# A change to a kernel

A Trainium2 kernel in Tile for eight cores. Each change is traced through the code before it is run; then its result is given, and at the end why.

## The inputs

From the reference program:

~~~python
kernel_name = 'mk_seq_preln_d1_jaxref_r8_45c972'
~~~

The reference program's inputs, by name, type and shape, before any split over the cores:

~~~text
L0_attn_x: bfloat16 [32, 256, 128]
L0_attn_Wq: bfloat16 [4, 128, 128]
L0_attn_bq: bfloat16 [4, 128]
L0_attn_Wk: bfloat16 [4, 128, 128]
L0_attn_bk: bfloat16 [4, 128]
L0_attn_Wv: bfloat16 [4, 128, 128]
L0_attn_bv: bfloat16 [4, 128]
L0_attn_Wo: bfloat16 [4, 128, 128]
L0_attn_bo: bfloat16 [4, 128]
L0_attn_u_bias: bfloat16 [4, 16, 8]
L0_attn_W1: bfloat16 [4, 512, 128]
L0_attn_b1: bfloat16 [4, 512]
L0_attn_W2: bfloat16 [4, 128, 512]
L0_attn_b2: bfloat16 [4, 128]
L0_attn_ln1_w: bfloat16 [4, 128]
L0_attn_ln1_b: bfloat16 [4, 128]
L0_attn_ln2_w: bfloat16 [4, 128]
L0_attn_ln2_b: bfloat16 [4, 128]
L0_ffn_router_w: bfloat16 [16, 128]
L0_ffn_correction_bias: bfloat16 [16]
L0_ffn_gate_w: bfloat16 [16, 128, 32]
L0_ffn_up_w: bfloat16 [16, 128, 32]
L0_ffn_down_w: bfloat16 [16, 32, 128]
L0_ffn_shared_gate_w: bfloat16 [256, 128]
L0_ffn_shared_up_w: bfloat16 [256, 128]
L0_ffn_shared_down_w: bfloat16 [128, 256]
~~~

## The kernel

This version passes the check below.

~~~python
import numpy as np
import concourse.bass as bass
from concourse import mybir
F32 = mybir.dt.float32
BF16 = mybir.dt.bfloat16
ALU = mybir.AluOpType
ACTF = mybir.ActivationFunctionType
PSUM = bass.MemoryType.PSUM
ENG = mybir.EngineType
NB = 4
NL = 4
S = 256
NH = 16
SC = 8 ** -0.5
def input_shard_spec():
    return {"L0_attn_x": (("core_a", "core_b", "hbm"), None, None)}
def _tables():
    pos = np.arange(S, dtype=np.float64)
    w = 1.0 / 10000.0 ** (np.arange(0, 8, 2, dtype=np.float64) / 8)
    sn = np.sin(pos[None, :] * w[:, None])
    cs = np.cos(pos[None, :] * w[:, None])
    shift = np.where(pos < 1, 0.0, np.where(pos < 4, 10.0, np.where(pos < 8, 25.0, np.where(
        pos < 16, 40.0, np.where(pos < 64, 50.0, 68.0)))))
    tq = np.zeros((128, S), np.float32)
    tk = np.zeros((128, 4, S), np.float32)
    for j in range(4):
        o = 32 * j
        tq[o:o + 8] = SC
        tq[o + 8:o + 12] = sn * SC
        tq[o + 12:o + 16] = cs * SC
        tq[o + 16:o + 20] = sn * SC
        tq[o + 20:o + 24] = cs * SC
        tq[o + 24] = -shift
        tk[o + 8:o + 12, j] = cs
        tk[o + 12:o + 16, j] = cs
        tk[o + 16:o + 20, j] = sn
        tk[o + 20:o + 24, j] = -sn
        tk[o + 24, j] = 1.0
    return tq, tk
class Op:
    __slots__ = ("eng", "dur", "fn", "deps", "prio", "pool", "tile", "users", "start", "end", "idx", "seq", "rel", "due")
LAT = {"PE": 190, "DVE": 120, "ACT": 210, "POOL": 110, "SP": 2300}
WINDOW = 0.0
CHW = 512
PE_MASKS = (10, 11)
V_ENG = "DVE"
PAIRS = ((0, 1), (2, 3))
class Graph:
    def __init__(self, bufs):
        self.ops = []
        self.bufs = bufs
        self.act_seq = []
    def op(self, eng, dur, fn, deps=(), prio=0.0, pool=None, uses=(), seq=None, rel=0.0):
        o = Op()
        o.due = None
        o.eng, o.dur, o.fn, o.prio, o.pool, o.seq = eng, dur, fn, prio, pool, seq
        o.deps = [d for d in list(deps) + list(uses) if d is not None]
        o.users = [o]
        o.rel = rel
        o.tile = None
        o.start = o.end = None
        o.idx = len(self.ops)
        for u in uses:
            u.users.append(o)
        self.ops.append(o)
        return o
    def schedule(self):
        free = {e: 0.0 for e in ("PE", "DVE", "ACT", "POOL", "SP")}
        hist = {p: [] for p in self.bufs}
        todo = {e: [o for o in self.ops if o.eng == e] for e in free}
        order = []
        left = len(self.ops)
        si = 0
        table = None
        pos = {k: i for i, k in enumerate(self.act_seq)}
        for o in self.ops:
            o.due = pos[o.seq[0]] if o.eng == "ACT" and o.seq is not None else 1000
        for o in reversed(self.ops):
            for d in o.deps:
                d.due = min(d.due, o.due)
        chunks = [(k, i) for k in self.act_seq if k[0] == "e" for i in range(6144 // CHW)]
        turn = chunks[:1]
        ci = 0
        while left:
            best = None
            for e, lst in todo.items():
                cands = []
                for o in lst:
                    if e == "ACT":
                        if o.seq is not None and (si >= len(self.act_seq) or o.seq[0] != self.act_seq[si]):
                            continue
                    elif o.seq is not None:
                        kind, n = o.seq
                        ps = pos[n[0]]
                        if ps > si + (1 if kind == "e" else 0) or (kind == "e" and turn[0] != n):
                            continue
                    t = free[e] + (1283 if e == "ACT" and o.seq is not None and o.seq[1] not in ("*", table) else 0)
                    t = max(t, o.rel)
                    ok = True
                    for d in o.deps:
                        if d.end is None:
                            ok = False
                            break
                        t = max(t, d.end + (55 if d.eng == e == "DVE" else 0 if d.eng == e else LAT[d.eng]))
                    if not ok:
                        continue
                    if o.pool is not None:
                        h = hist[o.pool]
                        n = self.bufs[o.pool]
                        if len(h) >= n:
                            for u in h[-n].users:
                                if u.end is None:
                                    ok = False
                                    break
                                t = max(t, u.end + (0 if u.eng == e else LAT[u.eng]))
                        if not ok:
                            continue
                    cands.append((t, o.due, o.prio, o.idx, o))
                if cands:
                    lim = min(c[0] for c in cands) + WINDOW
                    c = min((c for c in cands if c[0] <= lim), key=lambda c: c[1:4])
                    if best is None or c[0] < best[0]:
                        best = c
            assert best is not None, "schedule is stuck"
            t, o = best[0], best[-1]
            dur = o.dur
            if o.eng == "ACT" and o.seq is not None:
                table = table if o.seq[1] == "*" else o.seq[1]
                if o.seq[2]:
                    si += 1
            elif o.seq is not None and o.eng == "PE" and o.seq[0] == "e":
                ci += 1
                turn = chunks[ci:ci + 1]
            o.start = t
            o.end = t + dur
            free[o.eng] = o.end
            if o.pool is not None:
                hist[o.pool].append(o)
            todo[o.eng].remove(o)
            order.append(o)
            left -= 1
        self.order = order
        return order
    def emit(self):
        for o in self.schedule():
            o.fn(o)
def kernel(tc, ins, outs):
    nc = tc.nc
    out = outs[0]
    npbf = mybir.dt.np(BF16) if hasattr(mybir.dt, "np") else None
    import ml_dtypes
    npbf = ml_dtypes.bfloat16
    A = lambda n: ins["L0_attn_" + n]
    M = lambda n: ins["L0_ffn_" + n]
    tq_np, tk_np = _tables()
    tq_d = nc.inline_tensor(tq_np, name="tblq")
    tk_d = nc.inline_tensor(tk_np.reshape(128, 4 * S).astype(npbf), name="tblk")
    idb_d = nc.inline_tensor(np.eye(128).astype(npbf), name="identb")
    kk = np.arange(128)
    mn_d = nc.inline_tensor(np.where(kk[:, None] > kk[None, :], -1.0e30, 0.0).astype(npbf), name="mneg")
    idf_d = nc.inline_tensor(np.eye(16).astype(np.float32), name="identf")
    sel_np = np.zeros((128, 8, 128), np.float32)
    for i in range(8):
        sel_np[i, i, :] = 1.0
    sel_d = nc.inline_tensor(sel_np.reshape(128, 1024).astype(npbf), name="selrows")
    se_np = np.zeros((16, 512), np.float32)
    for e in range(16):
        se_np[e, 32 * e:32 * e + 32] = 1.0
    se_d = nc.inline_tensor(se_np.astype(npbf), name="selexp")
    import contextlib
    with contextlib.ExitStack() as ctx:
        P = lambda name, bufs, **k: ctx.enter_context(tc.tile_pool(name=name, bufs=bufs, **k))
        cst = P("cst", 1)
        sb = P("sb", 2)
        sbs = P("sbs", 4)
        pps = P("pps", 6144 // CHW)
        ps_s = P("ps_s", 2048 // CHW, space=PSUM)
        ps_c = P("ps_c", 1, space=PSUM)
        ps_m = P("ps_m", 3, space=PSUM)
        def mtile():
            return ps_m.tile([128, 512], F32, name="mt", tag="mt")
        xin = cst.tile([128, NB, 2, 128], BF16, name="xin")
        nc.sync.dma_start(out=xin[:].rearrange("p b k c -> p (b k) c"), in_=A("x")[:, :, :].rearrange("b (k p) c -> p (b k) c", p=128))
        idb = cst.tile([128, 128], BF16, name="idb")
        nc.sync.dma_start(out=idb[:], in_=idb_d[:, :])
        R1 = cst.tile([36, 128], BF16, name="R1")
        for i, n in enumerate(("ln1_w", "ln1_b", "ln2_w", "ln2_b", "bv")):
            nc.scalar.dma_start(out=R1[4 * i:4 * i + 4, :], in_=A(n)[:, :])
        nc.scalar.dma_start(out=R1[20:36, :], in_=A("b1")[:, :].rearrange("l (k p) -> (l k) p", p=128))
        bqr = cst.tile([16, 32], BF16, name="bqr")
        nc.scalar.dma_start(out=bqr[:], in_=A("bq")[:, :].rearrange("l (g r) -> (l g) r", g=4))
        ubr = cst.tile([16, 32], BF16, name="ubr")
        nc.scalar.dma_start(out=ubr[:], in_=A("u_bias")[:, :, :].rearrange("l (g j) d -> (l g) (j d)", g=4))
        idf = cst.tile([16, 16], F32, name="idf")
        nc.scalar.dma_start(out=idf[:], in_=idf_d[:, :])
        wraw = {}
        for n in ("Wk", "Wq", "Wv", "Wo"):
            wraw[n] = cst.tile([128, NL, 128], BF16, name="raw" + n)
            nc.sync.dma_start(out=wraw[n][:], in_=A(n)[:, :, :].rearrange("l o i -> o l i"))
        tq = cst.tile([128, S], F32, name="tq")
        nc.scalar.dma_start(out=tq[:], in_=tq_d[:, :])
        KM = [cst.tile([128, NH, S], BF16, name=f"KM{b}") for b in range(NB)]
        def load_km(b, eng):
            eng.dma_start(out=KM[b][:].rearrange("p (g j) t -> p g (j t)", g=4),
                          in_=tk_d[:, :].unsqueeze(1).broadcast_to([128, 4, 4 * S]))
        load_km(0, nc.sync)
        load_km(1, nc.scalar)
        wraw["W1"] = cst.tile([128, NL, 4, 128], BF16, name="rawW1")
        nc.scalar.dma_start(out=wraw["W1"][:], in_=A("W1")[:, :, :].rearrange("l (k p) i -> p l k i", p=128))
        wraw["W2"] = cst.tile([128, NL, 512], BF16, name="rawW2")
        nc.scalar.dma_start(out=wraw["W2"][:], in_=A("W2")[:, :, :].rearrange("l o i -> o l i"))
        load_km(2, nc.scalar)
        mneg = cst.tile([128, 128], BF16, name="mneg")
        nc.scalar.dma_start(out=mneg[:], in_=mn_d[:, :])
        brow = cst.tile([128, 128], BF16, name="brow")
        nc.vector.memset(brow[:], 0.0)
        nc.scalar.dma_start(out=brow[0:4, :], in_=A("bo")[:, :])
        nc.scalar.dma_start(out=brow[4:8, :], in_=A("b2")[:, :])
        sel = cst.tile([128, 8, 128], BF16, name="sel")
        nc.scalar.dma_start(out=sel[:], in_=sel_d[:, :].rearrange("p (i t) -> p i t", i=8))
        load_km(3, nc.scalar)
        gw = cst.tile([128, 16, 32], BF16, name="gw")
        uw = cst.tile([128, 16, 32], BF16, name="uw")
        dw = cst.tile([128, 6, 128], BF16, name="dw")
        rwr = cst.tile([16, 128], BF16, name="rwr")
        sgr = cst.tile([128, 2, 128], BF16, name="sgr")
        sur = cst.tile([128, 2, 128], BF16, name="sur")
        sdr = cst.tile([128, 256], BF16, name="sdr")
        selx = cst.tile([16, 512], BF16, name="selx")
        cbias = cst.tile([128, 16], BF16, name="cbias")
        def load_moe():
            nc.sync.dma_start(out=gw[:], in_=M("gate_w")[:, :, :].rearrange("e c h -> c e h"))
            nc.sync.dma_start(out=uw[:], in_=M("up_w")[:, :, :].rearrange("e c h -> c e h"))
            nc.sync.dma_start(out=dw[:, 0:4, :], in_=M("down_w")[:, :, :].rearrange("(k e) h c -> (e h) k c", k=4))
            nc.sync.dma_start(out=rwr[:], in_=M("router_w")[:, :])
            nc.sync.dma_start(out=sgr[:], in_=M("shared_gate_w")[:, :].rearrange("(k p) c -> p k c", p=128))
            nc.sync.dma_start(out=sur[:], in_=M("shared_up_w")[:, :].rearrange("(k p) c -> p k c", p=128))
            nc.sync.dma_start(out=sdr[:], in_=M("shared_down_w")[:, :])
            nc.sync.dma_start(out=selx[:], in_=se_d[:, :])
            nc.sync.dma_start(out=cbias[:], in_=M("correction_bias")[:].rearrange("(o e) -> o e", o=1).broadcast_to([128, 16]))
        mhalf = cst.tile([128, 2], F32, name="mhalf")
        nc.gpsimd.memset(mhalf[:], -0.5)
        V = cst.tile([128, 36], F32, name="V")
        VB = cst.tile([128, 4], BF16, name="VB")
        vec = lambda i, l: V[:, 4 * i + l:4 * i + l + 1]
        vb1 = lambda l, k: V[:, 20 + 4 * l + k:21 + 4 * l + k]
        BQ = cst.tile([16, 4, 32], F32, name="BQ")
        nc.vector.memset(BQ[:], 0.0)
        nc.vector.memset(BQ[:, :, 24:25], 1.0)
        VQ = cst.tile([128, 16], F32, name="VQ")
        WQ = [cst.tile([128, 4, 4, 32], BF16, name=f"WQ{l}") for l in range(NL)]
        WK = [cst.tile([128, 4, 4, 32], BF16, name=f"WK{l}") for l in range(NL)]
        WT = [cst.tile([128, 4, 128], BF16, name=f"WT{l}") for l in range(NL)]
        W1T = [cst.tile([128, 4, 128], BF16, name=f"W1T{l}") for l in range(NL)]
        W2T = [cst.tile([128, 4, 128], BF16, name=f"W2T{l}") for l in range(NL)]
        VK = [cst.tile([128, 4], F32, name=f"VK{l}") for l in range(NL)]
        for l in range(NL):
            (nc.gpsimd if l < 2 else nc.vector).memset(WK[l][:], 0.0)
            (nc.gpsimd if l < 2 else nc.vector).memset(WQ[l][:], 0.0)
        G = Graph({"m": 3, "c": 1, "s": 2048 // CHW})
        def talloc(o):
            if o.pool == "m":
                o.tile = ps_m.tile([128, 512], F32, name="mt", tag="mt")
            elif o.pool == "s":
                o.tile = ps_s.tile([128, CHW], F32, name="sp", tag="sp")
            elif o.pool == "c":
                o.tile = ps_c.tile([128, 512], F32, name="cp", tag="cp")
            return o.tile
        READY = {}
        def prep_vec():
            def f1(o):
                nc.tensor.transpose(talloc(o)[:].bitcast(BF16)[:, 0:36], R1[:], idb[0:36, 0:36])
            def f2(o):
                vtb = a.tile[:].bitcast(BF16)
                nc.vector.tensor_copy(V[:], vtb[:, 0:36])
                nc.vector.tensor_copy(VB[:], vtb[:, 4:8])
            a = G.op("PE", 60, f1, prio=-3.0, pool="m", rel=6200.0)
            READY["v"] = G.op("DVE", 180, f2, prio=-3.0, uses=[a])
            def f3(o):
                bq3 = bqr[:].rearrange("p (j d) -> p j d", j=4)
                ub3 = ubr[:].rearrange("p (j d) -> p j d", j=4)
                nc.vector.tensor_copy(BQ[:, :, 0:8], bq3)
                nc.vector.tensor_tensor(out=BQ[:, :, 8:16], in0=bq3, in1=ub3, op=ALU.add)
                nc.vector.tensor_copy(BQ[:, :, 16:20], BQ[:, :, 12:16])
                nc.vector.tensor_copy(BQ[:, :, 20:24], BQ[:, :, 8:12])
            b_ = G.op("DVE", 480, f3, prio=-0.5, rel=7400.0)
            t = G.op("PE", 60, lambda o: nc.tensor.transpose(talloc(o)[:, 0:16], BQ[:].rearrange("p j r -> p (j r)"), idf[:]),
                     deps=[b_], prio=-0.5, pool="m", rel=8200.0)
            READY["vq"] = G.op("DVE", 90, lambda o: nc.vector.tensor_copy(VQ[:], t.tile[:, 0:16]), prio=-0.5, uses=[t])
        def prep_attn(l):
            pr = l * 4 - 2.0
            rel = 4.2e3 if l == 0 else 24e3 + 38e3 * (l - 1)
            def f1(o):
                t = talloc(o)[:].bitcast(BF16)
                for i, n in enumerate(("Wq", "Wk", "Wv", "Wo")):
                    nc.tensor.transpose(t[:, 128 * i:128 * i + 128], wraw[n][:, l, :], idb[:])
            a = G.op("PE", 270, f1, prio=pr, pool="m", rel=rel)
            b_ = G.op("DVE", 600, lambda o: nc.vector.tensor_copy(WT[l][:].rearrange("p a b -> p (a b)"), a.tile[:].bitcast(BF16)[:, 0:512]),
                      prio=pr, uses=[a])
            def f2(o):
                q4 = WT[l][:, 0, :].rearrange("p (g j d) -> p g j d", g=4, j=4)
                for (x0, x1, s0) in ((0, 8, 0), (8, 16, 0), (16, 20, 4), (20, 24, 0)):
                    nc.gpsimd.tensor_copy(WQ[l][:, :, :, x0:x1], q4[:, :, :, s0:s0 + x1 - x0])
            k = G.op("POOL", 230, lambda o: nc.gpsimd.tensor_copy(
                WK[l][:, :, :, 0:8], WT[l][:, 1, :].rearrange("p (g j d) -> p g j d", g=4, j=4)), prio=pr, deps=[b_])
            q = G.op("POOL", 820, f2, prio=pr, deps=[b_])
            def f3(o):
                kb = talloc(o)
                for g in range(4):
                    nc.tensor.matmul(kb[:, g:g + 1], lhsT=WK[l][:, g].rearrange("p j r -> p (j r)"), rhs=VB[:, l:l + 1], start=True, stop=True)
            m = G.op("PE", 110, f3, prio=pr, deps=[k, READY["v"]], pool="m")
            v = G.op("DVE", 70, lambda o: nc.vector.tensor_scalar(out=VK[l][:], in0=m.tile[:, 0:4], scalar1=-1.0, scalar2=None, op0=ALU.mult),
                     prio=pr, uses=[m])
            READY["wt", l], READY["wq", l], READY["wk", l], READY["vk", l] = b_, q, k, v
        def prep_ffn(l):
            pr = l * 4 - 1.0
            rel = 18e3 + 38e3 * l
            def f1(o):
                t = talloc(o)[:].bitcast(BF16)
                for k in range(4):
                    nc.tensor.transpose(t[:, 128 * k:128 * k + 128], wraw["W1"][:, l, k, :], idb[:])
                    nc.tensor.transpose(t[:, 512 + 128 * k:640 + 128 * k], wraw["W2"][:, l, 128 * k:128 * k + 128], idb[:])
            a = G.op("PE", 540, f1, prio=pr, pool="m", rel=rel)
            READY["w1", l] = G.op("DVE", 340, lambda o: nc.vector.tensor_copy(
                W1T[l][:].rearrange("p a b -> p (a b)"), a.tile[:].bitcast(BF16)[:, 0:512]), prio=pr, uses=[a])
            READY["w2", l] = G.op("DVE", 340, lambda o: nc.vector.tensor_copy(
                W2T[l][:].rearrange("p a b -> p (a b)"), a.tile[:].bitcast(BF16)[:, 512:1024]), prio=pr, uses=[a])
        sgT = cst.tile([128, 2, 128], BF16, name="sgT")
        suT = cst.tile([128, 2, 128], BF16, name="suT")
        rwT = cst.tile([128, 16], BF16, name="rwT")
        def prep_moe():
            pr = 13.0
            def f1(o):
                t = talloc(o)[:].bitcast(BF16)
                for k in range(2):
                    nc.tensor.transpose(t[:, 128 * k:128 * k + 128], sgr[:, k, :], idb[:])
                    nc.tensor.transpose(t[:, 256 + 128 * k:384 + 128 * k], sur[:, k, :], idb[:])
                    nc.tensor.transpose(t[:, 512 + 128 * k:640 + 128 * k], sdr[:, 128 * k:128 * k + 128], idb[:])
                nc.tensor.transpose(t[:, 768:784], rwr[:], idb[0:16, 0:16])
            def f2(o):
                t = a.tile[:].bitcast(BF16)
                nc.vector.tensor_copy(sgT[:].rearrange("p a b -> p (a b)"), t[:, 0:256])
                nc.vector.tensor_copy(suT[:].rearrange("p a b -> p (a b)"), t[:, 256:512])
                nc.vector.tensor_copy(dw[:, 4:6, :].rearrange("p a b -> p (a b)"), t[:, 512:768])
                nc.vector.tensor_copy(rwT[:], t[:, 768:784])
            a = G.op("PE", 500, f1, prio=pr, pool="m", rel=130e3)
            READY["moe"] = G.op("DVE", 800, f2, prio=pr, uses=[a])
        h = [cst.tile([128, 2, 128], F32, name=f"h{b}") for b in range(NB)]
        VA = [cst.tile([128, 2, NH, 9], BF16, name=f"VA{b}") for b in range(NB)]
        for b in range(NB):
            nc.gpsimd.memset(VA[b][:, :, :, 8:9], 1.0)
        RL = cst.tile([128, NB * NL, 2 * NH], F32, name="RL")
        z_ = [cst.tile([128, 2, 128], BF16, name=f"z{b}") for b in range(NB)]
        xT_ = [cst.tile([128, S], BF16, name=f"xT{b}") for b in range(NB)]
        fT_ = [cst.tile([128, S], BF16, name=f"fT{b}") for b in range(NB)]
        kc_ = [cst.tile([128, 4, S], BF16, name=f"kc{b}") for b in range(NB)]
        qa_ = [cst.tile([128, 4, S], BF16, name=f"qa{b}") for b in range(NB)]
        hid_ = [cst.tile([128, 4, S], BF16, name=f"hid{b}") for b in range(NB)]
        cx_ = [cst.tile([128, 2, NH, 8], BF16, name=f"cx{b}") for b in range(NB)]
        cT_ = [cst.tile([128, S], BF16, name=f"cT{b}") for b in range(NB)]
        HR = {}
        def layernorm(src, eps, z, dep, pr, rel=0.0):
            st = sbs.tile([128, 2, 6], F32, name="st", tag="st", bufs=8)
            mv = sbs.tile([128, 2, 2], F32, name="mv", tag="mv", bufs=8)
            rs = sbs.tile([128, 2], F32, name="rs", tag="rs", bufs=8)
            def f1(o):
                for k in range(2):
                    nc.vector.bn_stats(st[:, k, :], src[:, k, :])
                for k in range(2):
                    nc.vector.bn_aggr(mv[:, k, :], st[:, k, :])
                nc.vector.tensor_scalar(out=rs[:], in0=mv[:, :, 1], scalar1=eps, scalar2=None, op0=ALU.add)
            def f2(o):
                for k in range(2):
                    nc.vector.tensor_scalar(out=z[:, k, :], in0=src[:, k, :], scalar1=mv[:, k, 0:1],
                                            scalar2=rs[:, k:k + 1], op0=ALU.subtract, op1=ALU.mult)
            a = G.op("DVE", 740, f1, deps=dep, prio=pr, rel=rel)
            p = G.op("POOL", 664, lambda o: nc.gpsimd.tensor_tensor(out=rs[:], in0=rs[:], in1=mhalf[:], op=ALU.pow), deps=[a], prio=pr)
            return G.op("DVE", 512, f2, deps=[p], prio=pr)
        def normT(b, dep, eps, w, bias, dst, pr):
            n = layernorm(h[b], eps, z_[b], dep, pr)
            def f1(o):
                t = talloc(o)[:].bitcast(BF16)
                for k in range(2):
                    nc.tensor.transpose(t[:, 128 * k:128 * k + 128], z_[b][:, k, :], idb[:])
            def f2(o):
                t = a.tile[:].bitcast(BF16)
                if w is None:
                    nc.vector.tensor_copy(dst[:], t[:, 0:256])
                else:
                    nc.vector.tensor_scalar(out=dst[:], in0=t[:, 0:256], scalar1=w, scalar2=bias, op0=ALU.mult, op1=ALU.add)
            a = G.op("PE", 132, f1, deps=[n], prio=pr, pool="m")
            return G.op("DVE", 320, f2, deps=[READY["v"]], uses=[a], prio=pr)
        KD = {}
        QE = {}
        VE = {}
        def pre(b, l):
            pr = 4.0 * l + b + 0.2
            xT, kc, qa = xT_[b], kc_[b], qa_[b]
            x = normT(b, [HR[b]], 1e-6, vec(0, l), vec(1, l), xT, pr)
            def kmm(g2):
                def f1(o):
                    kp = talloc(o)
                    for gg in range(2):
                        nc.tensor.matmul(kp[:, 256 * gg:256 * gg + 256], lhsT=WK[l][:, 2 * g2 + gg].rearrange("p j r -> p (j r)"),
                                         rhs=xT[:], start=True, stop=True)
                a = G.op("PE", 262, f1, deps=[x, READY["wk", l]], prio=pr, pool="m")
                def f2(o):
                    nc.vector.tensor_tensor(out=kc[:, 2 * g2:2 * g2 + 2, :], in0=a.tile[:].rearrange("p (g t) -> p g t", g=2),
                                            in1=VK[l][:, 2 * g2:2 * g2 + 2].unsqueeze(2).broadcast_to([128, 2, S]), op=ALU.add)
                return G.op("DVE", 602, f2, deps=[READY["vk", l]], uses=[a], prio=pr)
            ks = [kmm(0), kmm(1)]
            KP = []
            for g2 in range(2):
                def fc(o, g2=g2):
                    for j in range(2):
                        nc.gpsimd.tensor_copy(KM[b][32 * j:32 * j + 8, 8 * g2 + j:8 * g2 + 8:4, :].bitcast(F32),
                                              kc[32 * j:32 * j + 8, 2 * g2:2 * g2 + 2, :].bitcast(F32))
                KP.append(G.op("POOL", 600, fc, deps=[ks[g2]], prio=pr, rel=(9.5e3 + 3.5e3 * b) if l == 0 else 0.0))
            def fd(o):
                for j in range(2, 4):
                    nc.sync.dma_start(out=KM[b][32 * j:32 * j + 8, j:16:4, :], in_=kc[32 * j:32 * j + 8, :, :])
            kd = G.op("SP", 1100, fd, deps=ks, prio=pr, rel=(9.5e3 + 3.5e3 * b) if l == 0 else 0.0)
            KD[b] = [KP[0], KP[1], kd]
            def qmm(g2):
                def f1(o):
                    qp = talloc(o)
                    for gg in range(2):
                        nc.tensor.matmul(qp[:, 256 * gg:256 * gg + 256], lhsT=WQ[l][:, 2 * g2 + gg].rearrange("p j r -> p (j r)"),
                                         rhs=xT[:], start=True, stop=True)
                a = G.op("PE", 262, f1, deps=[x, READY["wq", l]], prio=pr + 0.02, pool="m")
                def f2(o):
                    for gg in range(2):
                        g = 2 * g2 + gg
                        nc.vector.scalar_tensor_tensor(
                            out=qa[:, g, :], in0=a.tile[:, 256 * gg:256 * gg + 256], scalar=VQ[:, 4 * l + g:4 * l + g + 1],
                            in1=tq[:], op0=ALU.add, op1=ALU.mult)
                return G.op("DVE", 792, f2, deps=[READY["vq"]], uses=[a], prio=pr + 0.02)
            QE[b] = [qmm(0), qmm(1)]
            def fv(o):
                vp = talloc(o)
                for k in range(2):
                    nc.tensor.matmul(vp[:, 128 * k:128 * k + 128], lhsT=xT[:, 128 * k:128 * k + 128],
                                     rhs=WT[l][:, 2, :], start=True, stop=True)
            v = G.op("PE", 132, fv, deps=[x, READY["wt", l]], prio=pr + 0.04, pool="m")
            VE[b] = G.op(V_ENG, 331, lambda o: (nc.vector.tensor_copy if V_ENG == "DVE" else nc.scalar.copy)(
                VA[b][:, :, :, 0:8], v.tile[:, 0:256].rearrange("p (k h d) -> p k h d", k=2, h=NH)), uses=[v], prio=pr + 0.04)
        CP = {}
        def att(b, l):
            pr = 4.0 * l + b + 0.3
            qa = qa_[b]
            cpo = None
            chunks = []
            for kb, g2, j2 in ((0, 0, 0), (0, 1, 0), (1, None, 0), (0, 0, 1), (0, 1, 1), (1, None, 1)):
                if CHW == 1024:
                    chunks.append((kb, g2, j2, [(g, 2 * j2 + j) for g in (range(4) if g2 is None else (2 * g2, 2 * g2 + 1)) for j in range(2)]))
                else:
                    for gh in ((0, 1), (2, 3)) if g2 is None else ((2 * g2,), (2 * g2 + 1,)):
                        chunks.append((kb, gh[0] // 2, j2, [(g, 2 * j2 + j) for g in gh for j in range(2)]))
            for n, (kb, g2, j2, heads) in enumerate(chunks):
                p = pr + 0.01 * n
                last = n == len(chunks) - 1
                pts = [None]
                W = S if kb == 0 else 128
                pem = n in PE_MASKS
                f = CHW / 1024.0
                def fs(o, kb=kb, W=W, heads=heads, pem=pem):
                    sp = talloc(o)
                    for i, (g, j) in enumerate(heads):
                        first_ = i % (512 // W) == 0
                        if pem and first_:
                            nb = 512 // W
                            bank = sp[:, W * i:W * i + 512].rearrange("p (j t) -> p j t", j=nb)
                            nc.tensor.matmul(bank[:, :, 0:128], lhsT=idb[:], rhs=mneg[:].unsqueeze(1).broadcast_to([128, nb, 128]),
                                             start=True, stop=False, skip_group_check=True)
                        nc.tensor.matmul(sp[:, W * i:W * i + W], lhsT=KM[b][:, 4 * g + j, 128 * kb:128 * kb + 128],
                                         rhs=qa[:, g, 128 * kb:256], start=not pem, stop=True, skip_group_check=True)
                kd = [KD[b][0], KD[b][1]] if g2 is None else [KD[b][g2]]
                if j2 == 1:
                    kd = [KD[b][2]]
                s1 = G.op("PE", f * (528 + (528 if kb else 264) * pem), fs, deps=kd + (QE[b] if g2 is None else [QE[b][g2]]), prio=p, pool="s",
                          seq=("e", (("e", b, l), n)))
                def fe(o, s1=s1, pts=pts):
                    pts[0] = pps.tile([128, CHW], BF16, name="pt", tag="pt")
                    nc.scalar.activation(pts[0][:], s1.tile[:], ACTF.Exp)
                e0 = e1 = G.op("ACT", 51 + 0.833 * CHW, fe, uses=[s1], prio=p, seq=(("e", b, l), "e", last))
                def fm(o, pts=pts, n=len(heads)):
                    p3 = pts[0][:].rearrange("p (j t) -> p j t", j=n)[:, :, 0:128]
                    nc.gpsimd.affine_select(out=p3, in_=p3, compare_op=ALU.is_ge, fill=0.0,
                                            base=0, pattern=[[0, n], [1, 128]], channel_multiplier=-1)
                if not pem:
                    e1 = G.op("POOL", 95 + (940 if kb else 470) * f, fm, deps=[e1], prio=p)
                def fp(o, kb=kb, W=W, heads=heads, pts=pts, first=(n == 0)):
                    if first:
                        talloc(o)
                        CP[b] = o.tile
                    c4 = CP[b][:, 0:288].rearrange("p (k h d) -> p k h d", k=2, h=NH)
                    for i, (g, j) in enumerate(heads):
                        hd = 4 * g + j
                        for k in ((1,) if kb else (1, 0)):
                            c0 = W * i + (0 if kb else 128 * k)
                            nc.tensor.matmul(c4[:, k, hd, :], lhsT=pts[0][:, c0:c0 + 128],
                                             rhs=VA[b][:, kb, hd, :], start=first and i == 0 and k == 1, stop=True, skip_group_check=True)
                if cpo is None:
                    cpo = G.op("PE", 216 * f, fp, deps=[e1, VE[b]], prio=p, pool="c")
                    pv = cpo
                else:
                    pv = G.op("PE", 216 * f, fp, deps=[e1, VE[b], pv], uses=[cpo], prio=p)
            return cpo, pv
        def post(b, l, cpo, pv):
            pr = 4.0 * l + b + 0.5
            cx, cT = cx_[b], cT_[b]
            def f1(o):
                c4 = cpo.tile[:, 0:288].rearrange("p (k h d) -> p k h d", k=2, h=NH)
                r = RL[:, l * NB + b, :].rearrange("p (k h) -> p k h", k=2)
                nc.vector.reciprocal(r, c4[:, :, :, 8])
                nc.vector.tensor_tensor(out=cx[:], in0=c4[:, :, :, 0:8], in1=r.unsqueeze(3).broadcast_to([128, 2, NH, 8]), op=ALU.mult)
            a = G.op("DVE", 720, f1, deps=[pv], uses=[cpo], prio=pr)
            def f2(o):
                t = talloc(o)[:].bitcast(BF16)
                for k in range(2):
                    nc.tensor.transpose(t[:, 128 * k:128 * k + 128], cx[:, k].rearrange("p h d -> p (h d)"), idb[:])
            t1 = G.op("PE", 132, f2, deps=[a], prio=pr, pool="m")
            c = G.op("DVE", 260, lambda o: nc.vector.tensor_scalar(
                out=cT[:], in0=t1.tile[:].bitcast(BF16)[:, 0:256], scalar1=vec(4, l), scalar2=None, op0=ALU.add), uses=[t1], prio=pr)
            def f3(o):
                ot = talloc(o)
                for k in range(2):
                    ob = ot[:, 128 * k:128 * k + 128]
                    nc.tensor.matmul(ob, lhsT=sel[:, l, :], rhs=brow[:], start=True, stop=False)
                    nc.tensor.matmul(ob, lhsT=cT[:, 128 * k:128 * k + 128], rhs=WT[l][:, 3, :], start=False, stop=True)
            m = G.op("PE", 264, f3, deps=[c], prio=pr, pool="m")
            HR[b] = G.op("DVE", 335, lambda o: nc.vector.tensor_tensor(
                out=h[b][:].rearrange("p k c -> p (k c)"), in0=m.tile[:, 0:256],
                in1=h[b][:].rearrange("p k c -> p (k c)"), op=ALU.add), uses=[m], prio=pr)
        def ffn(b, l):
            pr = 4.0 * l + b + 0.7
            fT, hid = fT_[b], hid_[b]
            x = normT(b, [HR[b]], 1e-6, vec(2, l), vec(3, l), fT, pr)
            gs = []
            for k2 in range(2):
                def f1(o, k2=k2):
                    f = talloc(o)
                    for kk in range(2):
                        nc.tensor.matmul(f[:, 256 * kk:256 * kk + 256], lhsT=W1T[l][:, 2 * k2 + kk, :], rhs=fT[:], start=True, stop=True)
                a = G.op("PE", 262, f1, deps=[x, READY["w1", l]], prio=pr, pool="m", seq=("g", (("g", b, l), k2)))
                def f2(o, k2=k2, a=a):
                    for kk in range(2):
                        k = 2 * k2 + kk
                        nc.scalar.activation(hid[:, k, :], a.tile[:, 256 * kk:256 * kk + 256], ACTF.Gelu, bias=vb1(l, k))
                gs.append(G.op("ACT", 716, f2, uses=[a], prio=pr, seq=(("g", b, l), "g", k2 == 1)))
            def f3(o):
                ot = talloc(o)
                for t in range(2):
                    ob = ot[:, 128 * t:128 * t + 128]
                    nc.tensor.matmul(ob, lhsT=sel[:, 4 + l, :], rhs=brow[:], start=True, stop=False)
                    if l == NL - 1:
                        nc.tensor.matmul(ob, lhsT=idb[:], rhs=xin[:, b, t, :], start=False, stop=False)
                    for k in range(4):
                        nc.tensor.matmul(ob, lhsT=hid[:, k, 128 * t:128 * t + 128], rhs=W2T[l][:, k, :], start=False, stop=(k == 3))
            m = G.op("PE", 660, f3, deps=gs + [READY["w2", l]], prio=pr, pool="m")
            HR[b] = G.op("DVE", 335, lambda o: nc.vector.tensor_tensor(
                out=h[b][:].rearrange("p k c -> p (k c)"), in0=m.tile[:, 0:256],
                in1=h[b][:].rearrange("p k c -> p (k c)"), op=ALU.add), uses=[m], prio=pr)
        fin = cst.tile([128, NB, 2, 128], BF16, name="fin")
        every = cst.tile([128, 8, NB, 2, 128], BF16, name="every")
        thr = cst.tile([128, 4, 4], F32, name="thr")
        nc.gpsimd.memset(thr[:], 0.0)
        nc.gpsimd.affine_select(out=thr[:], in_=thr[:], compare_op=ALU.is_ge, fill=1.0, base=0,
                                pattern=[[-1, 4], [1, 4]], channel_multiplier=0)
        MX = {}
        def moe_in(b):
            MX[b] = normT(b, [HR[b]], 1e-5, None, None, xT_[b], 16.0 + b)
        def route(pair):
            pr = 16.0 + pair[-1] + 0.1
            nm = pair[0]
            T = lambda n, shp, dt=F32: cst.tile(shp, dt, name=f"{n}{nm}")
            N = 2 * len(pair)
            def f1(o):
                lg = talloc(o)
                for i, b in enumerate(pair):
                    for k in range(2):
                        c = 16 * (2 * i + k)
                        nc.tensor.matmul(lg[:, c:c + 16], lhsT=xT_[b][:, 128 * k:128 * k + 128], rhs=rwT[:], start=True, stop=True)
            lgo = G.op("PE", 120, f1, deps=[MX[b] for b in pair] + [READY["moe"]], prio=pr, pool="m", seq=("t", (("t", nm), 0)))
            sc = T("sc", [128, N, 16])
            th = G.op("ACT", 120, lambda o: nc.scalar.activation(sc[:].rearrange("p k e -> p (k e)"), lgo.tile[:, 0:16 * N], ACTF.Tanh, scale=0.5),
                      uses=[lgo], prio=pr, seq=(("t", nm), "*", True))
            sbi = T("sbi", [128, N, 16])
            hi, lo = T("hi", [128, 4 * N, 2]), T("lo", [128, 4 * N, 2])
            t1, t2, gs = T("t1", [128, 4 * N]), T("t2", [128, 4 * N]), T("gs", [128, N, 4])
            ge, eq = T("ge", [128, N, 4, 4]), T("eq", [128, N, 4, 4])
            rk = T("rk", [128, N, 4])
            mk, mr, m8 = T("mk", [128, N, 16]), T("mr", [128, N, 16]), T("m8", [128, N, 8])
            wsel, ws, cw = T("wsel", [128, N, 16]), T("ws", [128, N]), T("cw", [128, N, 16], BF16)
            V_ = nc.vector
            def r1(o):
                V_.tensor_scalar(out=sc[:], in0=sc[:], scalar1=0.5, scalar2=0.5, op0=ALU.mult, op1=ALU.add)
                V_.tensor_tensor(out=sbi[:], in0=sc[:], in1=cbias[:].unsqueeze(1).broadcast_to([128, N, 16]), op=ALU.add)
                s5 = sbi[:].rearrange("p k (g a c) -> p (k g) a c", g=4, a=2)
                V_.tensor_tensor(out=hi[:], in0=s5[:, :, :, 0], in1=s5[:, :, :, 1], op=ALU.max)
                V_.tensor_tensor(out=lo[:], in0=s5[:, :, :, 0], in1=s5[:, :, :, 1], op=ALU.min)
                V_.tensor_tensor(out=t1[:], in0=hi[:, :, 0], in1=hi[:, :, 1], op=ALU.min)
                V_.tensor_tensor(out=t2[:], in0=lo[:, :, 0], in1=lo[:, :, 1], op=ALU.max)
                V_.tensor_tensor(out=t1[:], in0=t1[:], in1=t2[:], op=ALU.max)
                V_.tensor_tensor(out=t2[:], in0=hi[:, :, 0], in1=hi[:, :, 1], op=ALU.max)
                V_.tensor_tensor(out=gs[:].rearrange("p k g -> p (k g)"), in0=t1[:], in1=t2[:], op=ALU.add)
            def r2(o):
                gj = gs[:].unsqueeze(2).broadcast_to([128, N, 4, 4])
                gi = gs[:].unsqueeze(3).broadcast_to([128, N, 4, 4])
                V_.tensor_tensor(out=ge[:], in0=gj, in1=gi, op=ALU.is_gt)
                V_.tensor_tensor(out=eq[:], in0=gj, in1=gi, op=ALU.is_equal)
                V_.tensor_tensor(out=eq[:], in0=eq[:], in1=thr[:].unsqueeze(1).broadcast_to([128, N, 4, 4]), op=ALU.mult)
                V_.tensor_tensor(out=ge[:], in0=ge[:], in1=eq[:], op=ALU.add)
                V_.tensor_reduce(out=rk[:], in_=ge[:], op=ALU.add, axis=mybir.AxisListType.X)
                V_.tensor_scalar(out=rk[:], in0=rk[:], scalar1=1.5, scalar2=-1.0e30, op0=ALU.is_ge, op1=ALU.mult)
                V_.tensor_tensor(out=mk[:].rearrange("p k (g a) -> p (k g) a", g=4), in0=sbi[:].rearrange("p k (g a) -> p (k g) a", g=4),
                                 in1=rk[:].rearrange("p k g -> p (k g)").unsqueeze(2).broadcast_to([128, 4 * N, 4]), op=ALU.add)
                for k in range(N):
                    V_.max(m8[:, k, :], mk[:, k, :])
                V_.tensor_copy(m8[:, :, 4:8], m8[:, :, 0:1].broadcast_to([128, N, 4]))
                for k in range(N):
                    V_.match_replace(out=mr[:, k, :], in_to_replace=m8[:, k, :], in_values=mk[:, k, :], imm_value=-3.0e38)
            def r3(o):
                V_.tensor_tensor(out=wsel[:], in0=mk[:], in1=mr[:], op=ALU.not_equal)
                V_.tensor_tensor(out=wsel[:], in0=wsel[:], in1=sc[:], op=ALU.mult)
                V_.tensor_reduce(out=ws[:], in_=wsel[:], op=ALU.add, axis=mybir.AxisListType.X)
                V_.tensor_scalar(out=ws[:], in0=ws[:], scalar1=1e-20, scalar2=None, op0=ALU.add)
                V_.reciprocal(ws[:], ws[:])
                V_.tensor_tensor(out=cw[:], in0=wsel[:], in1=ws[:].unsqueeze(2).broadcast_to([128, N, 16]), op=ALU.mult)
            a = G.op("DVE", 1300, r1, deps=[th], prio=pr)
            a = G.op("DVE", 1900, r2, deps=[a], prio=pr)
            a = G.op("DVE", 850, r3, deps=[a], prio=pr)
            cT = cst.tile([16, N, 128], BF16, name=f"cwT{nm}")
            def f3(o):
                t = talloc(o)[:].bitcast(BF16)
                for k in range(N):
                    nc.tensor.transpose(t[0:16, 128 * k:128 * k + 128], cw[:, k, :], idb[:])
            t3 = G.op("PE", 66 * N, f3, deps=[a], prio=pr, pool="m")
            return cT, G.op("DVE", 65 + 133 * N, lambda o: nc.vector.tensor_copy(
                cT[:].rearrange("p k t -> p (k t)"), t3.tile[:].bitcast(BF16)[0:16, 0:128 * N]), uses=[t3], prio=pr)
        def experts(b, i, cT, cdep):
            pr = 16.0 + b + 0.2
            hb = h[b][:].rearrange("p k c -> p (k c)")
            xT = xT_[b]
            hm = cst.tile([128, 6, S], BF16, name=f"hm{b}")
            hs = []
            def wsel_(c, shared, routed):
                if c < 4:
                    return routed[:, 4 * c:4 * c + 4, :].rearrange("p e h -> p (e h)")
                return shared[:, c - 4, :]
            for c2 in (2, 0, 1):
                sg = cst.tile([128, 512], BF16, name=f"sg{b}{c2}")
                hv = hm[:, 2 * c2:2 * c2 + 2, :].rearrange("p a b -> p (a b)")
                def fg(o, c2=c2):
                    t = talloc(o)
                    for i in range(2):
                        nc.tensor.matmul(t[:, 256 * i:256 * i + 256], lhsT=wsel_(2 * c2 + i, sgT, gw), rhs=xT[:], start=True, stop=True)
                def fu(o, c2=c2):
                    t = talloc(o)
                    for i in range(2):
                        nc.tensor.matmul(t[:, 256 * i:256 * i + 256], lhsT=wsel_(2 * c2 + i, suT, uw), rhs=xT[:], start=True, stop=True)
                gp = G.op("PE", 262, fg, deps=[MX[b], READY["moe"]], prio=pr, pool="m", seq=("s", (("s", b), c2)))
                si = G.op("ACT", 480, lambda o, sg=sg, gp=gp: nc.scalar.activation(sg[:], gp.tile[:], ACTF.Silu), uses=[gp], prio=pr,
                          seq=(("s", b), "s", c2 == 1))
                up = G.op("PE", 262, fu, deps=[MX[b], READY["moe"], gp], prio=pr, pool="m")
                hu = G.op("DVE", 600, lambda o, sg=sg, up=up, hv=hv: nc.vector.tensor_tensor(out=hv, in0=up.tile[:], in1=sg[:], op=ALU.mult),
                          deps=[si], uses=[up], prio=pr)
                if c2 < 2:
                    ceb = cst.tile([128, 512], BF16, name=f"ceb{b}{c2}")
                    def fc(o, c2=c2):
                        t = talloc(o)
                        for j in range(2):
                            c = 2 * c2 + j
                            nc.tensor.matmul(t[:, 256 * j:256 * j + 256], lhsT=selx[:, 128 * c:128 * c + 128],
                                             rhs=cT[:, 2 * i:2 * i + 2, :].rearrange("p k t -> p (k t)"), start=True, stop=True)
                    ce = G.op("PE", 262, fc, deps=[cdep], prio=pr, pool="m", seq=("c", (("c", b), c2)))
                    cc = G.op("ACT", 480, lambda o, ce=ce, ceb=ceb: nc.scalar.copy(ceb[:], ce.tile[:]), uses=[ce], prio=pr,
                              seq=(("c", b), "*", c2 == 1))
                    hu = G.op("POOL", 600, lambda o, ceb=ceb, hv=hv: nc.gpsimd.tensor_tensor(out=hv, in0=ceb[:], in1=hv, op=ALU.mult),
                              deps=[hu, cc], prio=pr)
                hs.append(hu)
            def fo(o):
                t = talloc(o)
                for k in range(2):
                    for c in (4, 5, 0, 1, 2, 3):
                        nc.tensor.matmul(t[:, 128 * k:128 * k + 128], lhsT=hm[:, c, 128 * k:128 * k + 128], rhs=dw[:, c, :],
                                         start=(c == 4), stop=(c == 3))
            om = G.op("PE", 790, fo, deps=hs, prio=pr, pool="m")
            G.op("DVE", 335, lambda o: nc.vector.tensor_tensor(
                out=fin[:, b].rearrange("p k c -> p (k c)"), in0=om.tile[:, 0:256], in1=hb, op=ALU.add), uses=[om], prio=pr)
        prep_vec()
        prep_attn(0)
        h0 = [layernorm(xin[:, b], 1e-5, h[b], [], b * 0.25 - 1, rel=3600.0) for b in range(NB)]
        for b in range(NB):
            HR[b] = h0[b]
        prep_ffn(0)
        for b in range(NB):
            pre(b, 0)
        G.op("SP", 4000, lambda o: load_moe(), prio=30.0, rel=60e3)
        for l in range(NL):
            if l + 1 < NL:
                prep_attn(l + 1)
                prep_ffn(l + 1)
            else:
                prep_moe()
            for b in range(NB):
                post(b, l, *att(b, l))
                ffn(b, l)
                if l + 1 < NL:
                    pre(b, l + 1)
        for b in range(NB):
            moe_in(b)
        for pair in PAIRS:
            cT, cd = route(pair)
            for i, b in enumerate(pair):
                experts(b, i, cT, cd)
        seq = []
        for l in range(NL):
            seq += [("e", 0, l), ("e", 1, l)]
            seq += [("g", 0, l), ("e", 2, l), ("e", 3, l), ("g", 1, l), ("g", 2, l), ("g", 3, l)]
        seq += [("t", 0), ("s", 0), ("c", 0), ("s", 1), ("c", 1), ("t", 2), ("s", 2), ("s", 3), ("c", 2), ("c", 3)]
        G.act_seq = seq
        with tc.manual_schedule(engines={ENG.Activation, ENG.PE, ENG.DVE, ENG.Pool, ENG.SP}):
            G.emit()
        with tc.collective(replica_groups=[list(range(8))], shared_outs=[every[:]], sems=1) as cc:
            (recv,) = cc.sems
            cc.remote_dma_broadcast_einops(every[:].rearrange("p r b k c -> p r (b k c)"),
                                           fin[:].rearrange("p b k c -> p (b k c)"), remote_sem=recv, repeat="R p f -> S p R f")
            cc.wait_inc(recv, 16, acquire=[every[:]])
        for r in range(8):
            eng = (nc.sync, nc.scalar)[r % 2]
            eng.dma_start(out=out[4 * r:4 * r + 4].rearrange("b (k p) c -> p b k c", p=128), in_=every[:, r])
~~~

## The check

Each version is built for the chip and then run in the instruction-level simulator with its race detector on. The run must end, and the outputs must be finite and agree with the reference within bounds. A version can fail by a data race, a semaphore race, a deadlock, NaN or inf, wrong values, a read of memory that it has not written, or a refusal by the build. The simulator fills memory that was never written with NaN and refuses most reads of bytes that still belong to an earlier tile. Tile gives a tile its slot at its first write; tiles of one tag take their slots in the order in which the code first writes them, while other ready work may be reordered; a deadlock over slots is found when the kernel is built. The race detector takes semaphore waits and drains, with what follows from them, as order. Queue order serves between TensorE's matmuls and transposes, except in the row-tile case below; on another engine it does not order a compute instruction's write after an earlier compute instruction's read, whatever the distance. It also counts as data races, when nothing orders them, two engines on one PSUM bank and 32-partition quadrant, reads included; two matmuls from different row tiles of one tiling mode into one bank and quadrant; and two Pool instructions in which different Q7 cores both read or both write the same 16 partitions, the cores being counted from each operand's start partition. A wait on an engine's compute instruction covers its earlier compute instructions. Most reads of SBUF or PSUM bytes last written under another tensor's name are refused, padding included.

## Change 1, to the kernel above

~~~diff
--- before.py
+++ after.py
@@ -41,8 +41,8 @@
     __slots__ = ("eng", "dur", "fn", "deps", "prio", "pool", "tile", "users", "start", "end", "idx", "seq", "rel", "due")
 LAT = {"PE": 190, "DVE": 120, "ACT": 210, "POOL": 110, "SP": 2300}
 WINDOW = 0.0
-CHW = 512
-PE_MASKS = (10, 11)
+CHW = 1024
+PE_MASKS = ()
 V_ENG = "DVE"
 PAIRS = ((0, 1), (2, 3))
 class Graph:
@@ -173,7 +173,7 @@
         cst = P("cst", 1)
         sb = P("sb", 2)
         sbs = P("sbs", 4)
-        pps = P("pps", 6144 // CHW)
+        pps = P("pps", 10240 // CHW)
         ps_s = P("ps_s", 2048 // CHW, space=PSUM)
         ps_c = P("ps_c", 1, space=PSUM)
         ps_m = P("ps_m", 3, space=PSUM)
@@ -257,7 +257,7 @@
         for l in range(NL):
             (nc.gpsimd if l < 2 else nc.vector).memset(WK[l][:], 0.0)
             (nc.gpsimd if l < 2 else nc.vector).memset(WQ[l][:], 0.0)
-        G = Graph({"m": 3, "c": 1, "s": 2048 // CHW})
+        G = Graph({"m": 3, "c": 1, "s": 2048 // CHW, "p": 10240 // CHW})
         def talloc(o):
             if o.pool == "m":
                 o.tile = ps_m.tile([128, 512], F32, name="mt", tag="mt")
@@ -482,13 +482,13 @@
                 def fe(o, s1=s1, pts=pts):
                     pts[0] = pps.tile([128, CHW], BF16, name="pt", tag="pt")
                     nc.scalar.activation(pts[0][:], s1.tile[:], ACTF.Exp)
-                e0 = e1 = G.op("ACT", 51 + 0.833 * CHW, fe, uses=[s1], prio=p, seq=(("e", b, l), "e", last))
+                e0 = e1 = G.op("ACT", 51 + 0.833 * CHW, fe, uses=[s1], prio=p, pool="p", seq=(("e", b, l), "e", last))
                 def fm(o, pts=pts, n=len(heads)):
                     p3 = pts[0][:].rearrange("p (j t) -> p j t", j=n)[:, :, 0:128]
                     nc.gpsimd.affine_select(out=p3, in_=p3, compare_op=ALU.is_ge, fill=0.0,
                                             base=0, pattern=[[0, n], [1, 128]], channel_multiplier=-1)
                 if not pem:
-                    e1 = G.op("POOL", 95 + (940 if kb else 470) * f, fm, deps=[e1], prio=p)
+                    e1 = G.op("POOL", 95 + (940 if kb else 470) * f, fm, uses=[e0], prio=p)
                 def fp(o, kb=kb, W=W, heads=heads, pts=pts, first=(n == 0)):
                     if first:
                         talloc(o)
@@ -501,10 +501,10 @@
                             nc.tensor.matmul(c4[:, k, hd, :], lhsT=pts[0][:, c0:c0 + 128],
                                              rhs=VA[b][:, kb, hd, :], start=first and i == 0 and k == 1, stop=True, skip_group_check=True)
                 if cpo is None:
-                    cpo = G.op("PE", 216 * f, fp, deps=[e1, VE[b]], prio=p, pool="c")
+                    cpo = G.op("PE", 216 * f, fp, deps=[e1, VE[b]], uses=[e0], prio=p, pool="c")
                     pv = cpo
                 else:
-                    pv = G.op("PE", 216 * f, fp, deps=[e1, VE[b], pv], uses=[cpo], prio=p)
+                    pv = G.op("PE", 216 * f, fp, deps=[e1, VE[b], pv], uses=[cpo, e0], prio=p)
             return cpo, pv
         def post(b, l, cpo, pv):
             pr = 4.0 * l + b + 0.5
@@ -716,8 +716,7 @@
                 experts(b, i, cT, cd)
         seq = []
         for l in range(NL):
-            seq += [("e", 0, l), ("e", 1, l)]
-            seq += [("g", 0, l), ("e", 2, l), ("e", 3, l), ("g", 1, l), ("g", 2, l), ("g", 3, l)]
+            seq += [("e", b, l) for b in range(NB)] + [("g", b, l) for b in range(NB)]
         seq += [("t", 0), ("s", 0), ("c", 0), ("s", 1), ("c", 1), ("t", 2), ("s", 2), ("s", 3), ("c", 2), ("c", 3)]
         G.act_seq = seq
         with tc.manual_schedule(engines={ENG.Activation, ENG.PE, ENG.DVE, ENG.Pool, ENG.SP}):
~~~

### Trace

1. The hunks, in order.
 - Constants: `CHW` 512→1024, `PE_MASKS` (10, 11)→(). This touches the shape of the `sp` and `pt` tiles, the chunk list in `att`, and the mask branch.
 - `pps` bufs: 6144//512 = 12 becomes 10240//1024 = 10.
 - `Graph` gets pool "p" with 10; "s" goes from 4 to 2.
 - The exp op gets `pool="p"`.
 - The affine_select op changes from `deps=[e1]` to `uses=[e0]`.
 - Both PV ops add `e0` to `uses`.
 - `act_seq` per layer becomes e0 e1 e2 e3 g0 g1 g2 g3.

2. PSUM space. An `sp` tile is 1024 fp32 = 4 KiB = two banks; two of them take 4 banks. `cp` takes 1 and `mt` takes 3, for 8 of 8, the same as before (4+1+3). It fits exactly.

3. SBUF space, bytes per partition, small tiles rounded to 32.
 - Inputs up to `tq`: 7872. `KM`: 32768, giving 40640. Raw W1/W2: 8192, giving 48832. `mneg`, `brow`, `sel`: 2560, giving 51392.
 - MoE inputs: 6432, giving 57824. `mhalf`, `V`, `VB`, `BQ`, `VQ`: 800, giving 58624. Five weight families: 20480, giving 79104. `VK`: 128; `sgT`, `suT`, `rwT`: 1056, giving 80288.
 - `h`, `VA`, `RL`: 8448, giving 88736. `z`, `xT`, `fT`, `cx`, `cT`: 10240, giving 98976. `kc`, `qa`, `hid`: 24576, giving 123552. `fin`, `every`, `thr`: 18496, giving 142048.
 - Two routes: 5184 plus 2048, giving 149280. `hm`, `sg`, `ceb`: 32768, giving 182048. `sbs`: 1024, giving 183072. `pps`: 10 × 2048 = 20480, giving 203552.
 - Usable is about 208 KiB = 212992 (the Trainium skill, SBUF page). About 9.2 KiB is left, so there is no refusal for space.

4. Chunk shapes. With `CHW == 1024`, (0,0,0) gives g 0,1 × j 0,1 = 4 heads × W=256 = 1024 columns. (1,None,0) gives 4 g × 2 j = 8 heads × 128 = 1024. The list has 6 chunks, and `range(6144 // CHW)` gives 6 turns, n = 0..5, so `turn[0] != n` matches. Each score matmul writes `sp[:, W*i:W*i+W]`; 256- or 128-column steps never straddle column 512, so each stays in one bank. All of `sp` is written before exp reads it.

5. Does `start=not pem` = True on several matmuls of one bank destroy earlier scores? The Trainium skill's PSUM page says `first_mm` clears bits, not data. No score matmul accumulates, so the earlier columns stay intact.

6. Can one ACT instruction read two PSUM banks? `nc.scalar.activation(pts[0][:], s1.tile[:], ACTF.Exp)` reads 1024 elements. The Trainium skill's advanced-details page allows reading multiple PSUM banks with one instruction. The PE meanwhile writes the other `sp` tile, in other banks, or waits for release.

7. Mask. `pem` is now False everywhere, so `fm` runs on every chunk. For kb=0, n=4, `p3` is [128,4,128] of t=256: diagonal block, fill where q<k. Queries 128..255 against keys 0..127 need no mask. For kb=1, n=8, all of [128,8,128] is masked. Does exp of the formerly PE-masked scores overflow? Chunks with kb=1, j2=0 were already exponentiated before masking under the same 68 shift, and kb=0 masked scores with smaller shifts too. The newly exposed heads use the same formula, and overflow to inf would need a score near 156, far above the scale the shift table is built for. A finite value is replaced by 0.0. `mneg` is loaded but never read, which breaks no read.

8. Readiness with `g2=None`. `kd = [KD[b][0], KD[b][1]]` and `QE[b]` are both lists, so the sum is legal. For j2=1, `kd = [KD[b][2]]`, the DMA that fills j=2,3 for all g. For j2=0, g2=0, `KP[0]` covers heads `0+j:8:4`, that is g=0,1. Each score has its K and Q writers as deps.

9. PV accumulation. Chunk 0, i=0, k=1 is the only `start=True`. Issued first, it clears the `cp` bank. The others hit clear bits and overwrite, or, for kb=1, k=1, hit set bits and add. Columns are c4[k, hd], disjoint per head. j2 0/1 × g 0..3 cover all 16 heads. The chain through `pv` keeps chunk order, and TensorE writes land in issue order. Values hold.

10. Pool "p". Suspicion: may a `pt` slot be reused before its readers are emitted? The exp op carries `pool="p"`; its `users` are itself, `fm` (`uses=[e0]`) and `fp` (`uses=[..., e0]`). The eleventh exp needs `h[-10].users` all ended, so they are emitted earlier. `hist` has key "p" from `self.bufs`. `fe` makes the tile itself and never needs `talloc`. Emission order equals hist order on ACT, and Tile's 10 slots equal the modelled 10. Closed.

11. Can the list scheduler get stuck on "p" and "c"? ACT order is e0 (tiles 0–5), e1 (6–11). Tile 10 (e1 chunk 4) needs fp of e0 chunk 0, which needs `VE[0]`, a DVE copy with no ACT dependence inside the layer. Middle: e2 chunk 0 is tile 12, needing tile 2. Last: e3 chunk 5 is tile 23, needing tile 13 = e2 chunk 1, whose fp needs `c` freed by `post(1)`, a DVE op depending only on e1's fps. No cycle.

12. Could batch 1 take the single "c" slot before batch 0, leaving ACT with 10 full tiles? That needs `VE[1]` and e1's first exp before fp(0) is placed. `VE[0]` now has due = position of g0 = 4 and can lag behind K/Q ops of later batches, but `VE[1]` has due 5, and its xT comes later too. The scheduler always places the smallest start time, so fp(0), with exp and V both earlier, goes first. Later layers bring xT in g0..g3 order. Closed, though it rests on timing.

13. New `act_seq`. Score ops need `ps <= si+1`. With e1 as `si`, e2 chunks may issue. e0 of layer l+1 waits until `si` is at g3, by which time pre(0,l+1) needs only g0. g(b) PE ops need `ps <= si`; g0 needs post(0), whose chain has finished or can finish without ACT. The last flag is n==5 for e and k2==1 for g; equal-time ties go to the lower idx, so `si` never passes an unissued chunk. After the last e chunk `turn` is [], but no "e" PE op remains to index it.

14. Pool "m". `kmm` holds a slot until `READY["vk", l]`, which itself needs an "m" slot. Both wait on `READY["wk"]`, but `kmm` also waits on `x`, which itself needs `READY["v"]`, so the `vk` matmul is ready no later; where due ties, prio `l*4-2` puts the `vk` matmul first. No cycle appears.

15. Races. `pt` traffic ACT→Pool→PE→ACT goes through Tile tiles and generated semaphores. Each affine_select covers partitions from 0 on one `pt`, in place; different chunks use different slots, and reuse waits for PE's reads, which follow Pool. `load_moe` at 60e3 still precedes `prep_moe` at 130e3 in start-time order. The end collective is untouched.

16. Weighing. No certain fault was found. The riskiest point is exp taking a recycled `pt` slot before its readers are emitted, closed by `uses=[e0]` on `fm`, `uses=[e0]` or `uses=[cpo, e0]` on `fp`, and `hist["p"]`. What remains is a scheduler stall from the "c" order in step 12, judged unlikely. The forecast is that the version passes.

Verdict before the run: it passes the check (chance of passing: 87 in 100).

### Result

The version passed the check.

## Why change 1 passed

A near version deadlocked:

~~~text
concourse.bass_interp.DeadlockException: Deadlock detected!
Tile pt_818 (needed by I-819, InstActivation from kernel.py::484) is waiting for a slot of tag 'pt' (without tag= or offset=, a tile's tag is its name) of pool 'pps' (bufs=6); all of that tag's slots are held by pt_694, pt_716, pt_746, pt_763, pt_778, pt_802.
Tile sp_842 (needed by I-843, InstMatmult from kernel.py::475) is waiting for a slot of tag 'sp' (without tag= or offset=, a tile's tag is its name) of pool 'ps_s' (bufs=2); all of that tag's slots are held by sp_807, sp_820.
If the tiles on a line above must be live at the same time, raise bufs= for their tag or give some of them another tag.
[cut]
~~~

From that version to this one:

~~~diff
--- before.py
+++ after.py
@@ -174,5 +174,5 @@
         sb = P("sb", 2)
         sbs = P("sbs", 4)
-        pps = P("pps", 6144 // CHW)
+        pps = P("pps", 10240 // CHW)
         ps_s = P("ps_s", 2048 // CHW, space=PSUM)
         ps_c = P("ps_c", 1, space=PSUM)
@@ -258,5 +258,5 @@
             (nc.gpsimd if l < 2 else nc.vector).memset(WK[l][:], 0.0)
             (nc.gpsimd if l < 2 else nc.vector).memset(WQ[l][:], 0.0)
-        G = Graph({"m": 3, "c": 1, "s": 2048 // CHW})
+        G = Graph({"m": 3, "c": 1, "s": 2048 // CHW, "p": 10240 // CHW})
         def talloc(o):
             if o.pool == "m":
@@ -483,5 +483,5 @@
                     pts[0] = pps.tile([128, CHW], BF16, name="pt", tag="pt")
                     nc.scalar.activation(pts[0][:], s1.tile[:], ACTF.Exp)
-                e0 = e1 = G.op("ACT", 51 + 0.833 * CHW, fe, uses=[s1], prio=p, seq=(("e", b, l), "e", last))
+                e0 = e1 = G.op("ACT", 51 + 0.833 * CHW, fe, uses=[s1], prio=p, pool="p", seq=(("e", b, l), "e", last))
                 def fm(o, pts=pts, n=len(heads)):
                     p3 = pts[0][:].rearrange("p (j t) -> p j t", j=n)[:, :, 0:128]
@@ -489,5 +489,5 @@
                                             base=0, pattern=[[0, n], [1, 128]], channel_multiplier=-1)
                 if not pem:
-                    e1 = G.op("POOL", 95 + (940 if kb else 470) * f, fm, deps=[e1], prio=p)
+                    e1 = G.op("POOL", 95 + (940 if kb else 470) * f, fm, uses=[e0], prio=p)
                 def fp(o, kb=kb, W=W, heads=heads, pts=pts, first=(n == 0)):
                     if first:
@@ -502,8 +502,8 @@
                                              rhs=VA[b][:, kb, hd, :], start=first and i == 0 and k == 1, stop=True, skip_group_check=True)
                 if cpo is None:
-                    cpo = G.op("PE", 216 * f, fp, deps=[e1, VE[b]], prio=p, pool="c")
+                    cpo = G.op("PE", 216 * f, fp, deps=[e1, VE[b]], uses=[e0], prio=p, pool="c")
                     pv = cpo
                 else:
-                    pv = G.op("PE", 216 * f, fp, deps=[e1, VE[b], pv], uses=[cpo], prio=p)
+                    pv = G.op("PE", 216 * f, fp, deps=[e1, VE[b], pv], uses=[cpo, e0], prio=p)
             return cpo, pv
         def post(b, l, cpo, pv):
~~~

The weak place is the emission order against the `pt` slots. `G.emit()` runs each `fn` in the order that `schedule()` chose, under `tc.manual_schedule`, and `fe` takes a `pt` slot at the exp's first write. If `schedule()` does not know the slot count, it can place an exp before the PV matmuls that free its slot, and a later op on an engine's queue can then stand ahead of the op that would release it.

In this version `pool="p"` on the exp, with `"p": 10240 // CHW` equal to the bufs of `pps`, makes the loop `for u in h[-n].users` refuse an exp until all users of the tile ten back are placed. Those users are complete only because `fm` has `uses=[e0]` and `fp` has `uses=[e0]` or `uses=[cpo, e0]`.

The near version has none of this and 6 slots. Its message shows `pt_818`, needed by the activation I-819, waiting while six `pt` tiles hold the tag, and the matmul I-843 waiting for `sp` while `sp_807` and `sp_820` are held. Likely the PE queue stood at that score matmul, ahead of the PV matmuls that would free a `pt` slot; the message is cut before any further chain. The near version differs in both the count and the model, so no run separates them.

On a chip. No chip run of this version is shown, and a pass in the simulator leaves that open.

The trace in hindsight. Step 10 decided it: it names the pool model, all three users of a `pt` tile and the matching count of 10. Step 7 holds: the kernel before the change already exponentiated the kb=0 scores, small shifts included, before masking them; the heads newly exposed are those of chunks 10 and 11, kb=1, j2=1, all at shift 68. The pass shows finite outputs. Step 11's "needs `c` freed by `post(1)`" holds through one more link: fp of e2's first chunk takes `c` after post(1), and the fp of tile 13, e2 chunk 1, follows it by `pv`. Step 13 is loose in "equal-time ties go to the lower idx": the key is due, then prio, then idx, and the exp chunks are ordered by prio, with the same outcome. Step 12 rested on timing, and steps 13 and 14 on placement order; the pass closes them for this schedule. Step 3's sum was not checked by any printed total.

To carry over. When a hand-written scheduler fixes the emission order, check that each rotating tile tag whose first write it could place ahead of the ops that free its slot has a pool entry of the same count as its bufs, and that every reader of the tile is listed among its users.
